# Ordering of the gpsimd prologue: context hi/lo splits and the first query spread

A Trainium2 kernel in raw Bass, reviewed for correctness before it was run.

## The reference

~~~python
import numpy as np
import jax
import jax.numpy as jnp
def _softmax(x, axis=-1):
    return jax.nn.softmax(x, axis=axis)
def _gelu(x):
    return jax.nn.gelu(x, approximate=True)
def _silu(x):
    return jax.nn.silu(x)
def _sigmoid(x):
    return jax.nn.sigmoid(x)
def _layernorm(x, axis=-1, eps=1e-05):
    m = jnp.mean(x, axis=axis, keepdims=True)
    v = jnp.var(x, axis=axis, keepdims=True)
    return (x - m) / jnp.sqrt(v + eps)
def _scatter_add(tgt, idx, src, axis=0):
    return tgt.at[idx].add(src)
def _segment_sum(src, seg, n):
    return jax.ops.segment_sum(src, seg, n)
kernel_name = 'mk_perceiver_d1_seqx_r4_b5f8c8'
def setup_inputs(seed: int=0):
    np.random.seed(seed)
    _w = jnp.asarray
    def _rec_inputs():
        import jax
        import jax.numpy as jnp
        _rk = jax.random.key(seed)
        x = 7.22e-05 + 1 * jax.random.normal(jax.random.fold_in(_rk, 1), (64, 32, 256), jnp.float32)
        _lenS = 32 - jax.random.randint(jax.random.fold_in(_rk, 7), (64,), 0, max(1, 32 // 4) + 1, jnp.int32)
        _lenS2 = 257 - jax.random.randint(jax.random.fold_in(_rk, 8), (64,), 0, max(1, 257 // 4) + 1, jnp.int32)
        _ctx_768P = jax.random.normal(jax.random.fold_in(_rk, 11), (64, 16, 192), jnp.float32)
        _ctx_768c = jax.random.dirichlet(jax.random.fold_in(_rk, 511), 0.3 * jnp.ones((16,), jnp.float32), (64, 257))
        _ctx_768t = jnp.einsum('bsk,bkd->bsd', _ctx_768c, _ctx_768P)
        _ctx_768t = _ctx_768t * jax.lax.rsqrt(jnp.mean(jnp.square(_ctx_768t)) + 1e-12) * 0.953939
        ctx_768 = -0.000191848 + 0.999787 * (_ctx_768t + 0.3 * jax.random.normal(jax.random.fold_in(_rk, 611), (64, 257, 192), jnp.float32))
        return (x, ctx_768)
    x, ctx_768 = _rec_inputs()
    def _L0_xattn_setup():
        import jax, jax.numpy as jnp
        import numpy as np
        NUM_HEADS = 16
        CLAMP = 10000.0
        key = jax.random.key(seed)
        ks = jax.random.split(key, 8)
        B, Nq, Nkv, Cq, Ckv = (4, 512, 512, 256, 192)
        s_q = 1.0 / np.sqrt(Cq)
        s_kv = 1.0 / np.sqrt(Ckv)
        return {'query': jax.random.normal(ks[0], (B, Nq, Cq), jnp.float32), 'key_value': jax.random.normal(ks[1], (B, Nkv, Ckv), jnp.float32), 'Wq': jax.random.normal(ks[2], (Cq, Cq), jnp.float32) * s_q, 'bq': jnp.zeros((Cq,), jnp.float32), 'Wk': jax.random.normal(ks[3], (Ckv, Cq), jnp.float32) * s_kv, 'bk': jnp.zeros((Cq,), jnp.float32), 'Wv': jax.random.normal(ks[4], (Ckv, Cq), jnp.float32) * s_kv, 'bv': jnp.zeros((Cq,), jnp.float32), 'Wo': jax.random.normal(ks[5], (Cq, Cq), jnp.float32) * s_q, 'bo': jnp.zeros((Cq,), jnp.float32)}
    _L0_xattn_all = _L0_xattn_setup()
    _L0_xattn_in = {k: v for k, v in _L0_xattn_all.items() if k in ('Wq', 'bq', 'Wk', 'bk', 'Wv', 'bv', 'Wo', 'bo')}
    del _L0_xattn_all
    def _L0_attn_setup():
        import jax, jax.numpy as jnp
        import numpy as np
        T, B, H = (256, 32, 256)
        key = jax.random.key(seed)
        k1, k2, k3, k4 = jax.random.split(key, 4)
        s = 1.0 / np.sqrt(H)
        return {'inputs': jax.random.normal(k1, (T, B, H), dtype=jnp.float32), 'W': jax.random.normal(k2, (H, H), dtype=jnp.float32) * s, 'proj': jax.random.normal(k3, (H,), dtype=jnp.float32) * s, 'concat_w': jax.random.normal(k4, (H, 2 * H), dtype=jnp.float32) * s, 'concat_b': jnp.zeros((H,), dtype=jnp.float32)}
    _L0_attn_all = _L0_attn_setup()
    _L0_attn_in = {k: v for k, v in _L0_attn_all.items() if k in ('W', 'proj', 'concat_w', 'concat_b')}
    del _L0_attn_all
    def _L0_ffn_setup():
        import jax, jax.numpy as jnp
        import numpy as np
        TOP_K = 2
        EPS = 1e-09
        key = jax.random.key(seed)
        ks = jax.random.split(key, 6)
        B, T, D, H, E = (4, 512, 256, 512, 8)
        x = jax.random.normal(ks[0], (B, T, D), dtype=jnp.float32)
        Wg = jax.random.normal(ks[1], (E, D), dtype=jnp.float32) * 0.02
        W1 = jax.random.normal(ks[2], (E, 2 * H, D), dtype=jnp.float32) * 0.02
        b1 = jax.random.normal(ks[3], (E, 2 * H), dtype=jnp.float32) * 0.02
        Wo = jax.random.normal(ks[4], (D, H), dtype=jnp.float32) * 0.02
        bo = jax.random.normal(ks[5], (D,), dtype=jnp.float32) * 0.02
        return {'x': x, 'Wg': Wg, 'W1': W1, 'b1': b1, 'Wo': Wo, 'bo': bo}
    _L0_ffn_all = _L0_ffn_setup()
    _L0_ffn_in = {k: v for k, v in _L0_ffn_all.items() if k in ('Wg', 'W1', 'b1', 'Wo', 'bo')}
    del _L0_ffn_all
    return {'x': x, 'ctx_768': ctx_768, 'L0_xattn_Wq': _L0_xattn_in['Wq'], 'L0_xattn_bq': _L0_xattn_in['bq'], 'L0_xattn_Wk': _L0_xattn_in['Wk'], 'L0_xattn_bk': _L0_xattn_in['bk'], 'L0_xattn_Wv': _L0_xattn_in['Wv'], 'L0_xattn_bv': _L0_xattn_in['bv'], 'L0_xattn_Wo': _L0_xattn_in['Wo'], 'L0_xattn_bo': _L0_xattn_in['bo'], 'L0_attn_W': _L0_attn_in['W'], 'L0_attn_proj': _L0_attn_in['proj'], 'L0_attn_concat_w': _L0_attn_in['concat_w'], 'L0_attn_concat_b': _L0_attn_in['concat_b'], 'L0_ffn_Wg': _L0_ffn_in['Wg'], 'L0_ffn_W1': _L0_ffn_in['W1'], 'L0_ffn_b1': _L0_ffn_in['b1'], 'L0_ffn_Wo': _L0_ffn_in['Wo'], 'L0_ffn_bo': _L0_ffn_in['bo']}
def reference(x, ctx_768, L0_xattn_Wq, L0_xattn_bq, L0_xattn_Wk, L0_xattn_bk, L0_xattn_Wv, L0_xattn_bv, L0_xattn_Wo, L0_xattn_bo, L0_attn_W, L0_attn_proj, L0_attn_concat_w, L0_attn_concat_b, L0_ffn_Wg, L0_ffn_W1, L0_ffn_b1, L0_ffn_Wo, L0_ffn_bo):
    import jax
    import jax.numpy as jnp
    def _L0_xattn_ref(query, key_value, Wq, bq, Wk, bk, Wv, bv, Wo, bo):
        import jax, jax.numpy as jnp
        import numpy as np
        NUM_HEADS = 16
        CLAMP = 10000.0
        B, Nq, Cq = query.shape
        Nkv = key_value.shape[1]
        H = NUM_HEADS
        D = Cq // H
        scale = D ** (-0.5)
        q = (query @ Wq + bq).reshape(B, Nq, H, D).transpose(0, 2, 1, 3)
        k = (key_value @ Wk + bk).reshape(B, Nkv, H, D).transpose(0, 2, 1, 3)
        v = (key_value @ Wv + bv).reshape(B, Nkv, H, D).transpose(0, 2, 1, 3)
        attn = jnp.einsum('bhqd,bhkd->bhqk', q, k) * scale
        attn = jnp.clip(attn, -CLAMP, CLAMP)
        attn = jax.nn.softmax(attn, axis=-1)
        attn = jnp.where(jnp.any(jnp.isnan(attn)), jnp.asarray(1.0 / Nkv, attn.dtype), attn)
        x = jnp.einsum('bhqk,bhkd->bqhd', attn, v).reshape(B, Nq, Cq)
        return x @ Wo + bo
    def _L0_attn_ref(inputs, W, proj, concat_w, concat_b):
        import jax, jax.numpy as jnp
        import numpy as np
        T, B, H = (256, 32, 256)
        T_, B_, H_ = inputs.shape
        hp = jnp.tanh(jnp.einsum('sbh,hk->sbk', inputs, W))
        scores = jnp.einsum('sbk,k->sb', hp, proj)
        t_idx = jnp.arange(T_)
        mask = t_idx[None, :] < t_idx[:, None]
        neg = jnp.finfo(scores.dtype).min
        logits = jnp.where(mask[:, :, None], scores[None, :, :], neg)
        attn = jax.nn.softmax(logits, axis=1)
        context = jnp.einsum('tsb,sbh->tbh', attn, inputs)
        cat = jnp.concatenate([inputs, context], axis=-1)
        out = jnp.tanh(jnp.einsum('tbc,hc->tbh', cat, concat_w) + concat_b)
        out = out.at[:2].set(inputs[:2])
        return out
    def _L0_ffn_ref(x, Wg, W1, b1, Wo, bo):
        import jax, jax.numpy as jnp
        import numpy as np
        TOP_K = 2
        EPS = 1e-09
        E = Wg.shape[0]
        gate_logits = jnp.einsum('btd,ed->bte', x, Wg)
        gate_scores = jax.nn.softmax(gate_logits, axis=-1)
        topk_val, topk_idx = jax.lax.top_k(gate_scores, TOP_K)
        topk_val = topk_val / (topk_val.sum(axis=-1, keepdims=True) + EPS)
        comb = (jax.nn.one_hot(topk_idx, E, dtype=x.dtype) * topk_val[..., None]).sum(axis=-2)
        out = jnp.zeros_like(x)
        for e in range(E):
            h = jnp.einsum('btd,hd->bth', x, W1[e]) + b1[e]
            a, b = jnp.split(h, 2, axis=-1)
            g = a * jax.nn.sigmoid(b)
            eo = jnp.einsum('bth,dh->btd', g, Wo) + bo
            out = out + eo * comb[..., e:e + 1]
        return out
    x = x + _L0_xattn_ref(_layernorm(x, axis=-1), ctx_768, L0_xattn_Wq, L0_xattn_bq, L0_xattn_Wk, L0_xattn_bk, L0_xattn_Wv, L0_xattn_bv, L0_xattn_Wo, L0_xattn_bo)
    x = x + _L0_attn_ref(_layernorm(x, axis=-1), L0_attn_W, L0_attn_proj, L0_attn_concat_w, L0_attn_concat_b)
    x = x + _L0_ffn_ref(_layernorm(x, axis=-1), L0_ffn_Wg, L0_ffn_W1, L0_ffn_b1, L0_ffn_Wo, L0_ffn_bo)
    return x
_drawn_inputs = setup_inputs
def setup_inputs(seed=0):
    import zlib
    import numpy as np
    out = dict(_drawn_inputs(seed))
    spreads = {'L0_xattn_bq': (0.0, 0.372),
     'L0_xattn_bk': (0.0, 2.0),
     'L0_xattn_bv': (0.0, 0.1),
     'L0_xattn_bo': (0.0, 0.1),
     'L0_attn_concat_b': (0.0, 0.1)}
    factors = {'L0_ffn_b1': 22.851, 'L0_ffn_bo': 3.647}
    for name, (base, spread) in spreads.items():
        noise = np.random.default_rng([zlib.crc32(name.encode()), seed]).standard_normal(out[name].shape)
        drawn = base * np.exp(spread * noise) if base else spread * noise
        out[name] = jnp.asarray(drawn.astype(out[name].dtype))
    for name, factor in factors.items():
        out[name] = (out[name] * factor).astype(out[name].dtype)
    return out
~~~

## The kernel before

This version failed with a data race:

~~~text
RaceCondition: Serialization hazard (Pool instruction with Q7 core 4 reading SBUF partitions 64-79 then Pool instruction with Q7 core 0 reading SBUF partitions 64-79): the earlier instruction is Pool instruction #15 and engine Pool is only synchronized with Pool instructions through #14 when the current instruction issues; two Q7 cores both reading, or both writing, the same 16 SBUF partitions at the same time can corrupt data and hang the Pool engine (seen on trn2 hardware). Make the Pool engine wait for the earlier instruction's completion before it issues the current one.
Earlier instruction:
I-348 :  PL TensorTensor wait:S[s_qe]>=2 out=[dt.float32@QF_84_set:[[256, 128], [1, 128]]] in=[dt.float32@qT_73_set:[[4096, 128], [2048, 2], [0, 2], [1, 32]], dt.float32@cst_49_set+128:[[659, 128], [0, 2], [1, 2], [0, 32]]] op=AluOpType.mult  update:S[s_qb]++1
Current instruction:
I-350 :  PL TensorTensor wait:S[s_lo]>=3 out=[dt.float32r@hA_92_set+133644:[[2064, 64], [1, 516]]] in=[dt.float32@cx_91_set+133644:[[2064, 64], [1, 516]], dt.float32@hA_92_set+133644:[[2064, 64], [1, 516]]] op=AluOpType.subtract  update:S[s_lo]++1
~~~

Parts that the change does not touch are left out, as marked.

~~~python
from contextlib import ExitStack
import numpy as np
import concourse.bass as bass
from concourse import mybir
ALU = mybir.AluOpType
ACT = mybir.ActivationFunctionType
AX = mybir.AxisListType
F32 = mybir.dt.float32
F32R = mybir.dt.float32r
F16 = mybir.dt.float16
I32 = mybir.dt.int32
T, NQ, C, CK, NK = 64, 32, 256, 192, 257
NKP = 258
VC = 33
NT = T * NQ
NTILE = NT // 128
CLAMP = 10000.0
EPS = 1e-5
NEG = float(np.finfo(np.float32).min)
E, HF = 8, 512
NPAIR = T // 2
NS = 39
BASE = 16512
KB = 1024
C_ID = 0
C_GM = 128
C_OM = 132
C_R = 136
C_MN = 168
C_M01 = 232
C_IOTA = 234
C_U = 242
C_I128 = 370
C_ONE = 498
C_PE = 626
C_TH = 627
C_TOK = 643
C_END = 659
# ... lines 39 to 74 left out
def build(nc, d, out, vx_d, w1_d, y_d, g_d):
    ctx = ExitStack()
    with ctx:
        def sem(name):
            return ctx.enter_context(nc.semaphore(name))
        S4 = ctx.enter_context(nc.psum_tensor("scores", [128, 4, 512], F32))
        B = [S4[:, i, :] for i in range(4)]
        B += [ctx.enter_context(nc.psum_tensor(f"bank{i}", [128, 512], F32)) for i in range(4, 8)]
# ... lines 83 to 115 left out
        OT = put("OT", [128, 2, NT])
# ... lines 117 to 161 left out
        s_ve = sem("s_ve")
        s_qb = sem("s_qb")
        s_s = sem("s_s")
        s_cl = sem("s_cl")
# ... lines 166 to 181 left out
        qT = put("qT", [128, 2, NT])
        xnT = put("xnT", [128, 2, 512])
        wA = put("wA", [128, 2, 2 * C])
        wH = put("wH", [128, 2, 2 * C], F32R)
        wL = put("wL", [128, 2, 2 * C], F32R)
        Wq = put("Wq", [128, 2, C])
        base = put("base", [128, C])
        c256 = put("c256", [128, 2, T])
        PT = put("PT", [128, 2, 2, 4, 128])
        Pm = put("Pm", [128, 2, 4, NK])
        kT = put("kT", [128, 2, 2, NKP])
        QF = put("QF", [128, 2, 2, 2 * NQ])
        Vs = put("Vs", [128, 4, 2, 8, VC])
        vx = put("vx", [T, 2, 4, VC])
        R2 = put("R2", [128, 2, 2 * NQ])
        wst = [put("wst0", [128, 1024])]
        whl = [put("whl0", [128, 2, 1024], F32R)]
        bt = put("bt", [128, C])
        area(139, 207.75)
        cx = put("cx", [128, 2, 2, 2, NKP])
        hA = put("hA", [128, 2, 2, 2, NKP], F32R)
        lA = put("lA", [128, 2, 2, NKP], F32R)
        Vt = put("Vt", [128, T, 4, VC])
        tm = put("tm", [128, 2, 4, VC])
        Os = put("Os", [128, 2, 4, VC])
        Mb = put("Mb", [128, 2, 2, 4, 16])
        rc = put("rc", [128, 2, 4])
        nm = put("nm", [128, 2, 4])
        wst.append(put("wst1", [128, 1024]))
        whl.append(put("whl1", [128, 2, 1024], F32R))
        xa = xb
        gm = cst[:, C_GM:C_GM + 2]
        pO = B[7]
        uses = [(("x",), s_vxe, 1)] + [(("t", 0, k), s_t0e, k + 1) for k in range(2)] + [(("q", 0, m), s_qe, m + 1) for m in range(2)]
        for i in range(-1, T + 1):
            for p in range(2):
                if i + 1 < T:
                    uses += [(("k", i + 1, p), s_ke, 2 * (i + 1) + p + 1)]
                if 1 <= i:
                    uses += [(("p", i - 1, p), s_pte[p], i)]
            if i + 1 < T:
                uses += [(("v", i + 1), s_ve, i + 2)]
            if i == 0:
                uses += [(("b",), s_basee, 1)]
            if 0 <= i < 48 and i % 16 == 6:
                uses += [(("t", i // 16 + 1, k), s_t0e, 2 * (i // 16 + 1) + k + 1) for k in range(2)]
            if 0 <= i < 48 and i % 16 == 7:
                uses += [(("q", i // 16 + 1, m), s_qe, 2 * (i // 16 + 1) + m + 1) for m in range(2)]
        spot = {u[0]: n for n, u in enumerate(uses)}
        def held(*key):
            return B[4 + spot[key] % 3]
        def whalves(n):
            if n == 0:
                return [WaR[:, w, :, :].rearrange("p k n -> p (k n)") for w in range(2)]
            return [WcR[:, w, n - 1, :] for w in range(2)]
        with nc.Block() as block:
            @block.sync
            def _(sp):
                def load_x(g):
                    sp.dma_start(xa[:, 4 * g:4 * g + 4, :],
                                 d["x"].rearrange("(n a) b c -> (a b) n c", a=4)[:, 4 * g:4 * g + 4, :]
                                 ).then_inc(s_x[g], 16)
                xd = d["x"].rearrange("(n a) b c -> (a b) n c", a=4)
                sp.dma_start(xa[:, 0:2, :], xd[:, 0:2, :]).then_inc(s_xa, 16)
                sp.dma_start(xa[:, 2:4, :], xd[:, 2:4, :]).then_inc(s_x[0], 16)
                sp.dma_start(cst[:, :], d["cst"]).then_inc(s_c, 16)
                sp.dma_start(wA[:, 0, C:2 * C], d["Wv"][0:128, :]).then_inc(s_w, 16)
                sp.dma_start(wA[0:64, 1, C:2 * C], d["Wv"][128:192, :]).then_inc(s_w, 16)
                sp.dma_start(c256[:, 0, :], d["c256"][0:128, :]).then_inc(s_c6, 16)
                sp.dma_start(c256[0:64, 1, :], d["c256"][128:192, :]).then_inc(s_c6, 16)
                sp.dma_start(Wq[:, :, :], d["Wq"].rearrange("(k p) n -> p k n", p=128)).then_inc(s_c, 16)
                sp.dma_start(bcol[:, :], d["bcol"]).then_inc(s_c, 16)
                def load_ctx(j):
                    if j >= 2:
                        sp.wait_ge(s_lo, 2 * (j - 1))
                    s = s_cx[j % 2]
                    src = d["ctxT"]
                    sp.dma_start(cx[:, j % 2, 0, :, :], src[2 * j:2 * j + 2, 0:128, :].rearrange("b p n -> p b n")).then_inc(s, 16)
                    for h in range(2):
                        sp.dma_start(cx[64 * h:64 * h + 64, j % 2, 1, :, :],
                                     src[2 * j:2 * j + 2, 128:192, :].rearrange("b p n -> p b n")).then_inc(s, 16)
                load_ctx(1)
                sp.dma_start(Wo[:, :, :], d["xWo"].rearrange("(k p) n -> p k n", p=128)).then_inc(s_w3, 16)
                sp.dma_start(bcc[:, :, :], bcast(d["brow"], 128)).then_inc(s_w3, 16)
                sp.dma_start(R2[:, :, :], d["r2"]).then_inc(s_w3, 16)
                load_ctx(2)
                sp.wait_ge(s_vxe, 1)
                sp.wait_ge(s_v1, 2)
                sp.dma_start(vx_d, vx[:, :, :, :].rearrange("p a b c -> p (a b c)")).then_inc(s_vd, 16)
                sp.wait_ge(s_vd, 16)
                def load_tails(c):
                    for h in range(2):
                        sp.dma_start(Vt[64 * h:64 * h + 64, 16 * c:16 * c + 16, :, :].rearrange("p t a b -> p t (a b)"),
                                     bass.AP(tensor=vx_d.tensor, offset=16 * c * 8 * VC + h * 4 * VC,
                                             ap=[[0, 64], [8 * VC, 16], [1, 4 * VC]])).then_inc(s_vt[c], 16)
                def load_piece(q):
                    if q >= 2:
                        sp.wait_ge(w_l, q - 1)
                    sp.dma_start(wst[q % 2][:, :], d["W1T"][q // 2, 128 * (q % 2):128 * (q % 2) + 128, :]
                                 ).then_inc(w_d[q % 2], 16)
                def store_split(q):
                    sp.wait_ge(w_l, q + 1)
                    sp.dma_start(w1_d[q // 2, :, :, q % 2, :], whl[q % 2][:, :, :].bitcast(F32)).then_inc(w_s[q % 2], 16)
                load_tails(0)
                load_x(1)
                xbd = d["x"].rearrange("t (n b) c -> b t n c", b=2)
                for j in range(3, NPAIR):
                    load_ctx(j)
                    if 0 <= j - 8 < 2 * E:
                        store_split(j - 8)
                    if 0 <= j - 6 < 2 * E:
                        load_piece(j - 6)
                    if j in (5, 12, 20):
                        load_tails((5, 12, 20).index(j) + 1)
                    if j in (7, 15):
                        load_x((7, 15).index(j) + 2)
                    if j == 3:
                        sp.wait_ge(s_wl, 1)
                        sp.dma_start(wA[:, 0, :].rearrange("p (k n) -> p k n", k=2),
                                     d["aW"].rearrange("(k p) n -> p k n", p=128)).then_inc(s_w2, 16)
                        sp.dma_start(wA[:, 1, :], d["cwT"][0:128].rearrange("p k n -> p (k n)")).then_inc(s_w2, 16)
                        sp.dma_start(WgT[:, :, :], d["WgT"].rearrange("(k p) n -> p k n", p=128)).then_inc(s_w2, 16)
                    if j == 10:
                        sp.wait_ge(s_wsd, 4)
                        sp.dma_start(wA[:, 0, :], d["cwT"][128:256].rearrange("p k n -> p (k n)")).then_inc(s_ws, 16)
                    if j == 22:
                        sp.wait_ge(s_t0, 8)
                        sp.dma_start(xb[0:64, :, :], xbd[0]).then_inc(s_xb, 16)
                        sp.dma_start(xb[64:128, :, :], xbd[1]).then_inc(s_xb, 16)
            @block.gpsimd
            def _(g):
                g.memset(epw[:, 0, :], EPS).then_inc(s_ep, 1)
                g.memset(epw[:, 1, :], -0.5).then_inc(s_ep, 1)
                g.memset(vx[:, :, :, 32:33], 1.0).then_inc(s_v1, 1)
                g.memset(Vs[:, :, :, :, 32:33], 1.0).then_inc(s_v1, 1)
                def rstd(c):
                    k = slice(4 * c, 4 * c + 4)
                    g.wait_ge(s_mv, 4 * c + 4)
                    if c == 0:
                        g.wait_ge(s_ep, 2)
                    g.tensor_tensor(rs[:, k], mv[:, k, 1], epw[:, 0, k], ALU.add).then_inc(s_ep, 1)
                    g.wait_ge(s_ep, 3 + c)
                    g.tensor_tensor(rs[:, k], rs[:, k], epw[:, 1, k], ALU.pow).then_inc(s_rs, 1)
                    g.wait_ge(s_rs, c + 1)
                def wlow(n, h):
                    g.wait_ge(s_wsh, n + 1)
                    hi, lo = whalves(n)
                    c = slice(256 * h, 256 * h + 256)
                    g.tensor_tensor(lo[:, c], wA[:, n % 2, c], hi[:, c].bitcast(F32), ALU.subtract).then_inc(s_wsd, 1)
                    g.wait_ge(s_wsd, 2 * n + h + 1)
                rstd(0)
                def split(j, n):
                    b = j % 2
                    if n == 0:
                        g.wait_ge(s_cx[b], 48 * (j // 2 + 1))
                        g.wait_ge(s_v, 2 * (j - 1))
                    if n == 2 and j < 2:
                        g.wait_ge(s_cx[b], 48)
                    if n < 2:
                        g.tensor_scalar(hA[:, b, n, :, :], cx[:, b, n, :, :], 1.0, 1.0, ALU.mult, ALU.mult
                                        ).then_inc(s_hi, 1)
                    elif n == 2:
                        g.wait_ge(s_hi, 2 * j + 2)
                        g.tensor_tensor(lA[:, b, :, :], cx[:, b, 0, :, :], hA[:, b, 0, :, :].bitcast(F32), ALU.subtract
                                        ).then_inc(s_lo, 1)
                    else:
                        g.wait_ge(s_lo, 2 * j + 1)
                        g.tensor_tensor(hA[64:128, b, 1, :, :], cx[64:128, b, 1, :, :],
                                        hA[64:128, b, 1, :, :].bitcast(F32), ALU.subtract).then_inc(s_lo, 1)
                        g.wait_ge(s_lo, 2 * j + 2)
                def spread(i):
                    if i % 16 == 0:
                        g.wait_ge(s_qe, 2 * (i // 16) + 2)
                    if i >= 2:
                        g.wait_ge(s_s, 2 * (i - 1))
                    g.tensor_tensor(QF[:, i % 2, :, :].rearrange("p m (h q) -> p m h q", h=2),
                                    qT[:, :, NQ * i:NQ * i + NQ].unsqueeze(2).broadcast_to([128, 2, 2, NQ]),
                                    gm.unsqueeze(1).unsqueeze(3).broadcast_to([128, 2, 2, NQ]), ALU.mult
                                    ).then_inc(s_qb, 1)
                def tailpart(i):
                    g.wait_ge(s_ex, 4 * i + 4)
                    if i % 16 == 0:
                        g.wait_ge(s_vt[i // 16], 32)
                    if i >= 2:
                        g.wait_ge(s_oa, i - 1)
                    g.tensor_tensor(tm[:, i % 2, :, :], Vt[:, i, :, :],
                                    Pm[:, i % 2, :, NK - 1].unsqueeze(2).broadcast_to([128, 4, VC]), ALU.mult
                                    ).then_inc(s_tm, 1)
                def norm(i):
                    g.wait_ge(s_rc, i + 1)
                    if i >= 2:
                        g.wait_ge(s_o, i)
                    g.tensor_tensor(Mb[:, i % 2, :, :, :],
                                    Os[:, i % 2, :, 0:32].rearrange("p g (h c) -> p h g c", h=2),
                                    rc[:, i % 2, :].unsqueeze(1).unsqueeze(3).broadcast_to([128, 2, 4, 16]), ALU.mult
                                    ).then_inc(s_m, 1)
                split(0, 2)
                split(0, 3)
                split(1, 2)
                spread(0)
                split(1, 3)
                for i in range(T + 2):
                    if i + 1 < T:
                        spread(i + 1)
                    if 1 <= i <= T:
                        tailpart(i - 1)
                    j, n = (i + 3) // 2 if i % 2 else (i + 2) // 2, 0 if i % 2 else 2
                    go = 2 <= j < NPAIR
                    if go:
                        split(j, n)
                    if i >= 2:
                        norm(i - 2)
                    if go:
                        if n == 2:
                            g.wait_ge(s_m, i - 1)
                        split(j, n + 1)
                    q = (i - 9) // 2
                    if i % 2 and 0 <= q < 2 * E:
                        g.wait_ge(w_h, q + 1)
                        g.tensor_tensor(whl[q % 2][:, 1, :], wst[q % 2][:, :], whl[q % 2][:, 0, :].bitcast(F32),
                                        ALU.subtract).then_inc(w_l, 1)
                    if i % 16 == 2 and i < 48:
                        rstd(i // 16 + 1)
                    if i in (10, 12, 14, 16, 30, 32):
                        m = (10, 12, 14, 16, 30, 32).index(i)
                        wlow(m // 2, m % 2)
                    if i == 47:
                        g.wait_ge(s_xb, 32)
                        g.wait_ge(s_basee, 1)
                    if 47 <= i < 47 + NTILE:
                        m = i - 47
                        g.tensor_tensor(xb[:, m, :], xb[:, m, :], base[:, :], ALU.add).then_inc(s_xbb, 1)
                        g.wait_ge(s_xbb, m + 1)
            @block.vector
            def _(v):
                def stats(c):
                    if c == 0:
                        v.wait_ge(s_xa, 16)
                    else:
                        v.wait_ge(s_x[c], 16)
                    for n in range(4 * c, 4 * c + 4):
                        if n == 2:
                            v.wait_ge(s_x[0], 16)
                        v.bn_stats(st[:, n, :], xa[:, n, :]).then_inc(s_st, 1)
                    for n in range(4 * c, 4 * c + 4):
                        v.wait_ge(s_st, n + 1)
                        v.bn_aggr(mv[:, n, :], st[:, n, :]).then_inc(s_mv, 1)
                def xnorm(c):
                    v.wait_ge(s_mv, 4 * c + 4)
                    v.wait_ge(s_rs, c + 1)
                    for n in range(4 * c, 4 * c + 4):
                        v.tensor_scalar(xa[:, n, :], xa[:, n, :], mv[:, n, 0:1], rs[:, n:n + 1],
                                        ALU.subtract, ALU.mult).then_inc(s_xn, 1)
                def qevac(c):
                    for m in range(2):
                        v.wait_ge(s_q, 2 * c + m + 1)
                        v.tensor_scalar(qT[:, m, 512 * c:512 * c + 512], held("q", c, m)[:, :], bcol[:, m:m + 1], 0.25,
                                        ALU.add, ALU.mult).then_inc(s_qe, 1)
                v.memset(PT[:, 0, 0, :, :], 1.0).then_inc(s_fill, 1)
                stats(0)
                xnorm(0)
                v.wait_ge(s_wh, 1)
                v.tensor_tensor(wL[:, :, :], wA[:, :, :], wH[:, :, :].bitcast(F32), ALU.subtract).then_inc(s_wl, 1)
                v.wait_ge(s_vx, 1)
                v.wait_ge(s_v1, 1)
                v.tensor_copy(vx[:, :, :, 0:32], held("x")[0:T, 0:C].rearrange("p (a g c) -> p a g c", g=4, a=2)
                              ).then_inc(s_vxe, 1)
                qevac(0)
                def base_row():
                    v.wait_ge(s_base, 1)
                    v.tensor_tensor(base[:, :], held("b")[:, 0:C], bcc[:, 0, :], ALU.add).then_inc(s_basee, 1)
                def clip(i, p):
                    v.wait_ge(s_s, 2 * i + p + 1)
                    if i >= 2:
                        v.wait_ge(s_t, 2 * (i - 2) + p + 1)
                        v.wait_ge(s_tm, i - 1)
                    v.tensor_scalar(Pm[:, i % 2, 2 * p:2 * p + 2, :], S4[:, 2 * p:2 * p + 2, 0:NK], -CLAMP, CLAMP,
                                    ALU.max, ALU.min).then_inc(s_cl, 1)
                def negmax(i, p):
                    v.wait_ge(s_cl, 2 * i + p + 1)
                    v.tensor_reduce(nm[:, i % 2, 2 * p:2 * p + 2], Pm[:, i % 2, 2 * p:2 * p + 2, :], AX.X, ALU.max,
                                    negate=True).then_inc(s_nm, 1)
                def ptevac(i):
                    v.wait_ge(s_t, 2 * i + 2)
                    if i >= 2:
                        v.wait_ge(s_o, i - 1)
                    v.tensor_copy(PT[:, i % 2, 1, :, :].rearrange("p a b -> p (a b)"), held("p", i, 1)[:, :]
                                  ).then_inc(s_pte[1], 1)
                def total(i):
                    v.wait_ge(s_o, i + 1)
                    v.wait_ge(s_tm, i + 1)
                    if i >= 2:
                        v.wait_ge(s_m, i - 1)
                    v.tensor_tensor(Os[:, i % 2, :, :].rearrange("p a b -> p (a b)"), pO[:, 0:4 * VC],
                                    tm[:, i % 2, :, :].rearrange("p a b -> p (a b)"), ALU.add).then_inc(s_oa, 1)
                def recip(i):
                    v.wait_ge(s_oa, i + 1)
                    v.reciprocal(rc[:, i % 2, :], Os[:, i % 2, :, 32]).then_inc(s_rc, 1)
                def otevac(i):
                    v.wait_ge(s_o, i + 2)
                    v.tensor_copy(OT[:, :, :].rearrange("p m (b t) -> p m b t", t=T)[:, :, :, i],
                                  pO[:, 256:320].rearrange("p (m q) -> p m q", m=2)).then_inc(s_ote, 1)
                def bias_rows():
                    v.wait_ge(s_w3, 16 * 3)
                    v.tensor_copy(oneR[:, :], cst[:, C_ONE:C_ONE + 128])
                    v.tensor_copy(bR[:, 0:C], bcc[:, 1, :]).then_inc(s_br, 1)
                    v.wait_ge(s_br, 1)
                    v.tensor_tensor(bt[:, :], bcc[:, 1, :], bR[:, 0:C].bitcast(F32), ALU.subtract).then_inc(s_br, 1)
                    v.wait_ge(s_br, 2)
                    v.tensor_scalar(bR[:, C:2 * C], bR[:, 0:C].bitcast(F32), ident[:, 0:1], None, ALU.mult
                                    ).then_inc(s_br, 1)
                    v.wait_ge(s_br, 3)
                    v.scalar_tensor_tensor(out=bR[:, 0:C], in0=bt[:, :], scalar=ident[:, 1:2],
                                           in1=bR[:, C:2 * C].bitcast(F32), op0=ALU.mult, op1=ALU.add).then_inc(s_br, 1)
                    v.wait_ge(s_br, 4)
                    v.tensor_copy(bR[:, C:2 * C], bR[:, 0:C].bitcast(F32)).then_inc(s_br, 1)
                for i in range(T + 3):
                    if i < T:
                        for p in range(2):
                            clip(i, p)
                            negmax(i, p)
                    if 2 <= i < T + 2:
                        total(i - 2)
                        recip(i - 2)
                    if i >= 3:
                        otevac(i - 3)
                    if 1 <= i <= T:
                        ptevac(i - 1)
                    if i == 1:
                        base_row()
                    if i < 48:
                        c = i // 16 + 1
                        if i % 16 == 2:
                            stats(c)
                        if i % 16 == 4:
                            xnorm(c)
                        if i % 16 == 7:
                            qevac(c)
                    if i == 20:
                        bias_rows()
            @block.scalar
            def _(a):
                def qchunk(c):
                    for k in range(2):
                        a.wait_ge(s_t0, 2 * c + k + 1)
                        if c:
                            a.wait_ge(s_q, 2 * c)
                        a.activation(xnT[:, k, :], held("t", c, k)[:, :], ACT.Copy).then_inc(s_t0e, 1)
                def highs(j):
                    a.wait_ge(s_cx[j], 48)
                    for n in range(2):
                        a.activation(hA[:, j, n, :, :], cx[:, j, n, :, :], ACT.Copy).then_inc(s_hi, 1)
                src = d["ctxT"][0:2]
                a.dma_start(cx[:, 0, 0, :, :], src[:, 0:128, :].rearrange("b p n -> p b n")).then_inc(s_cx[0], 16)
                for h in range(2):
                    a.dma_start(cx[64 * h:64 * h + 64, 0, 1, :, :], src[:, 128:192, :].rearrange("b p n -> p b n")
                                ).then_inc(s_cx[0], 16)
                a.dma_start(wA[:, 0, 0:C], d["Wk"][0:128, :]).then_inc(s_w, 16)
                a.dma_start(wA[0:64, 1, 0:C], d["Wk"][128:192, :]).then_inc(s_w, 16)
                a.dma_start(wA[64:128, 1, 0:C], d["Wk"][128:192, :]).then_inc(s_w, 16)
                a.dma_start(wA[64:128, 1, C:2 * C], d["Wv"][128:192, :]).then_inc(s_w, 16)
                highs(0)
                a.wait_ge(s_w, 16 * 6)
                a.activation(wH[:, :, :], wA[:, :, :], ACT.Copy).then_inc(s_wh, 1)
                qchunk(0)
                highs(1)
                def kevac(i, m):
                    a.wait_ge(s_k, 2 * i + m + 1)
                    if i >= 2:
                        a.wait_ge(s_s, 2 * (i - 1))
                    a.activation(kT[:, i % 2, m, :], held("k", i, m)[:, 0:NKP], ACT.Identity, bias=bcol[:, 2 + m:3 + m]
                                 ).then_inc(s_ke, 1)
                def vevac(i):
                    a.wait_ge(s_v, i + 1)
                    if i == 0:
                        a.wait_ge(s_v1, 2)
                    if i >= 4:
                        a.wait_ge(s_o, i - 3)
                    a.activation(Vs[:, i % 4, :, :, 0:32],
                                 held("v", i)[:, :].rearrange("p (c g e) -> p c g e", c=2, g=8), ACT.Copy
                                 ).then_inc(s_ve, 1)
                def ptevac(i):
                    a.wait_ge(s_t, 2 * i + 1)
                    if i >= 2:
                        a.wait_ge(s_o, i - 1)
                    a.activation(PT[:, i % 2, 0, :, :].rearrange("p a b -> p (a b)"), held("p", i, 0)[:, :], ACT.Copy
                                 ).then_inc(s_pte[0], 1)
                def exps(i, g):
                    a.wait_ge(s_nm, 2 * i + g // 2 + 1)
                    a.activation(Pm[:, i % 2, g, :], Pm[:, i % 2, g, :], ACT.Exp, bias=nm[:, i % 2, g:g + 1]
                                 ).then_inc(s_ex, 1)
                for i in range(-1, T + 1):
                    if 0 <= i < T:
                        exps(i, 0)
                        exps(i, 1)
                    if i + 1 < T:
                        kevac(i + 1, 0)
                    if 1 <= i:
                        ptevac(i - 1)
                    if i + 1 < T:
                        kevac(i + 1, 1)
# ... lines 583 to 600 left out
            def _(t):
# ... lines 602 to 645 left out
                def scores(i):
                    t.wait_ge(s_qb, i + 1)
                    t.wait_ge(s_ke, 2 * i + 2)
                    if i:
# ... lines 650 to 704 left out
                for k in range(2):
                    K = 128 - 64 * k
# ... lines 707 to 752 left out
        L = put("L", [128, 4, 64])
        sm = put("sm", [128, 3, 4])
        Ab = put("Ab", [128, 4, 128])
        AT = put("AT", [128, 4, 128])
# ... lines 757 to 1612 left out
def kernel(**inputs):
# ... lines 1614 to 1642 left out
    d = {k: nc.dram_tensor("in_" + k, v.shape, F32, kind="ExternalInput").ap() for k, v in arrays.items()}
    out = nc.dram_tensor("out", [T, NQ, C], F32, kind="ExternalOutput").ap()
    vx_d = nc.dram_tensor("vx_d", [T, 8 * VC], F32, kind="Internal").ap()
    w1_d = nc.dram_tensor("w1_d", [E, 128, 2, 2, 1024], F32, kind="Internal").ap()
    y_d = nc.dram_tensor("y_d", [NT, C], F32, kind="Internal").ap()
    g_d = nc.dram_tensor("g_d", [NS * 128, HF], F32, kind="Internal").ap()
# ... lines 1649 to 1652 left out
~~~

## The change

The prologue on the gpsimd queue interleaves the hi/lo splitting of the first two context pairs with the spread of the first query block into `QF`. The split of the upper 64 partitions runs on a partition range that other Q7 cores serve in full-width instructions. The change makes the queue wait on `s_qb` for the first spread to complete before that half-width split issues. The main loop already does this with its wait on `s_m`.

~~~diff
--- before.py
+++ after.py
@@ -378,8 +378,9 @@
                 split(0, 2)
                 split(0, 3)
                 split(1, 2)
                 spread(0)
+                g.wait_ge(s_qb, 1)
                 split(1, 3)
                 for i in range(T + 2):
                     if i + 1 < T:
                         spread(i + 1)
~~~

## The check

The check is the build for the chip, then a run in the instruction-level simulator with its race detector on. The run must end, and the outputs must be finite and agree with the reference within bounds. The ways it can end:

A. it passes
B. a data race: two accesses to the same memory (SBUF, PSUM or DRAM) that nothing orders, a PSUM bank conflict among them
C. a semaphore race: a wait that different increments can meet, or an increment or clear that is not ordered with a wait and can change what the wait sees
D. deadlock or hang: instructions wait on each other for ever, whether the build finds the cycle, the simulator stops, or the run times out
E. NaN or inf turns up in an output or on the way
F. wrong values: finite, but they differ from the reference by more than the check allows
G. a read of memory that was never written or still holds another tile's data, or an access out of bounds
H. the build refuses the kernel: no space, an operand or instruction that the hardware rules do not allow, or a check of the builder such as low-precision accumulation
I. the chip stops the program with an error

## The review, before the run

**The reported hazard.** `split(1, 3)` works on `hA[64:128, ...]`. The message shows Q7 core 0 reading partitions 64-79 for it, while the full-width `spread(0)` uses core 4 there. The Trainium skill's GPSIMD page says consecutive Pool instructions are no barrier between cores, so a semaphore wait is needed. Before the change, the last wait ahead of `split(1, 3)` was `s_lo >= 3`. That covers `split(1, 2)`, instruction #14, but not `spread(0)`, instruction #15.

**The new wait.** `spread(0)` is the first instruction to raise `s_qb` (`.then_inc(s_qb, 1)`). In the code shown only `spread` raises it, so `g.wait_ge(s_qb, 1)` can be met only by `spread(0)` completing. Pool is then synchronized through #15, and nothing issues between that and the split. There is no ambiguous increment.

**Deadlock.** The wait is on Pool's own preceding instruction. `split(1, 3)` already stood behind `spread(0)` and its `s_qe >= 2` in queue order. No new cross-engine edge appears, only latency.

**Other half-width splits.**
- `split(0, 3)` waits `s_lo >= 1`, the completion of `split(0, 2)`, which is the instruction directly before it. Safe.
- In the loop, `split(j, 3)` occurs at even `i` from 2 to 60, with `j = (i + 2) // 2`. The order is `spread(i+1)`, `tailpart(i-1)`, `split(j, 2)`, `norm(i-2)`, then `g.wait_ge(s_m, i - 1)`.
- `norm(i-2)` raises `s_m` to exactly `i - 1`: 1 at `i = 2`, 59 at `i = 60`. It is the last Pool instruction before the split, so its completion covers spread and tailpart too. This relies on each core taking instructions in order, which matches the "through #14" wording of the detector.
- At `i = 0`, `j = 1` and `go` is false. Odd `i` gives `n = 0`, whose two splits are full width.
- The W1 subtract on odd trips carries no Pool wait of its own, but the next trip's `s_m` wait comes after it.

**Direction after the split.** Every `n == 3` call ends with `g.wait_ge(s_lo, 2 * j + 2)`. The counts are 2, 4, 6 and so on, two per pair, all from Pool. The next full-width instruction therefore cannot overlap it. `rstd`, `wlow` and the `xb` additions follow that wait and wait for themselves.

**Other Pool instructions.** The `vx` memset covers partitions 0-63 from partition 0, so its cores match the full-width mapping. The remaining first-phase instructions shown cover all 128 partitions.

**Buffers.**
- `hA` high to low: `split(j, 2)` waits `s_hi >= 2j + 2`. Scalar's `highs` supply counts 1-4. Pool's own raises begin at `split(2, 0)`, after the `s_hi >= 4` wait in `split(1, 2)`. Ordered.
- `hA`/`lA` reuse: `s_v >= 2 * (j - 1)` means every context of pair `j - 2` has had its V product. Safe.
- `cx` reuse: `load_ctx(j)` waits `s_lo >= 2 * (j - 1)`, so both splits of pair `j - 2` are done. Safe.
- `QF`: `spread(i)` waits `s_s >= 2 * (i - 1)`, so the scores of `i - 2` are finished. Safe.
- `tm`, `Os`, `rc`, `Mb`: guarded by `s_oa`, `s_m` and `s_o` at distance two. Counts agree.

**Values.** No operand, shape or arithmetic changes. The split stays high plus remainder in `F32R`, so accuracy is what the design already had.

**Least trust.** Most of the tensor engine's waits and the whole second phase are not shown, and the earlier run stopped in the prologue. A half-width Pool instruction there, or an unrelated hazard, could still appear. In the visible code the loop copy of this hazard is the one that could fail next, and `g.wait_ge(s_m, i - 1)` closes it.

Chances: A 0.86, B 0.07, C 0.01, D 0.02, E 0.01, F 0.02, G 0.005, H 0.005, I 0.00.

Forecast: A

## The result

The version deadlocked.

~~~text
DeadlockException: Deadlock detected!
simulate(): machine quiescent with 10 timeline(s) still parked — deadlock:
  core 0 I-1313: parked on SemWait { wait: SyncWait { sync_type: semaphore, id: 150, ant_name: Some("s_t"), wait_mode: sem_ge_imm, wait_value: Some(2), wait_reg: None }, receive_overhead_ns: 7 }
  core 0 I-1315: parked on DeviceAcquire { device: Engine { engine: DVE, component: WAIT_STAGE }, role: OTHER, parts: DeviceParts { mask: 65535, mode: 0 } }
  core 0 I-1318: parked on DeviceAcquire { device: Engine { engine: DVE, component: WAIT_STAGE }, role: OTHER, parts: DeviceParts { mask: 65535, mode: 0 } }
  core 0 I-140: parked on SemWait { wait: SyncWait { sync_type: semaphore, id: 126, ant_name: Some("s_lo"), wait_mode: sem_ge_imm, wait_value: Some(6), wait_reg: None }, receive_overhead_ns: 0 }
  core 0 I-2890: parked on SemWait { wait: SyncWait { sync_type: semaphore, id: 141, ant_name: Some("s_k"), wait_mode: sem_ge_imm, wait_value: Some(6), wait_reg: None }, receive_overhead_ns: 4 }
  core 0 I-366: parked on SemWait { wait: SyncWait { sync_type: semaphore, id: 149, ant_name: Some("s_ex"), wait_mode: sem_ge_imm, wait_value: Some(8), wait_reg: None }, receive_overhead_ns: 35 }
  core 0 I-368: parked on DeviceAcquire { device: Engine { engine: Pool, component: WAIT_STAGE }, role: OTHER, parts: DeviceParts { mask: 65535, mode: 0 } }
  core 0 I-370: parked on DeviceAcquire { device: Engine { engine: Pool, component: WAIT_STAGE }, role: OTHER, parts: DeviceParts { mask: 65535, mode: 0 } }
  core 0 I-372: parked on DeviceAcquire { device: Engine { engine: Pool, component: WAIT_STAGE }, role: OTHER, parts: DeviceParts { mask: 65535, mode: 0 } }
  core 0 I-4325: parked on SemWait { wait: SyncWait { sync_type: semaphore, id: 136, ant_name: Some("s_basee"), wait_mode: sem_ge_imm, wait_value: Some(1), wait_reg: None }, receive_overhead_ns: 12 }
  Core 0: PE waits for DVE, DVE waits for PE.
  Core 0: PE is stuck at I-4325 (EventSemaphore, just before kernel.py:638): s_basee (Sem136) is 0 and must be >= 1. DVE I-1315 (TensorTensor, kernel.py:453) would add 1, but comes 1 instruction after I-1313, where DVE is stuck.
  Core 0: DVE is stuck at I-1313 (TensorCopy, kernel.py:469): s_t (Sem150) is 1 and must be >= 2. PE I-4336 (Matmult, kernel.py:665) would add 1, but comes 10 instructions after I-4325, where PE is stuck; 126 more instructions would add to it.
[cut]
~~~

## The repair

A later version passed the same check. Against the failing version:

~~~diff
--- before.py
+++ after.py
@@ -502,19 +502,19 @@
                             clip(i, p)
                             negmax(i, p)
                     if 2 <= i < T + 2:
                         total(i - 2)
                         recip(i - 2)
                     if i >= 3:
                         otevac(i - 3)
                     if 1 <= i <= T:
                         ptevac(i - 1)
-                    if i == 1:
+                    if i == 0:
                         base_row()
                     if i < 48:
                         c = i // 16 + 1
                         if i % 16 == 2:
                             stats(c)
                         if i % 16 == 4:
                             xnorm(c)
                         if i % 16 == 7:
                             qevac(c)
~~~

## Why

**The fault.** The vector queue and the tensor queue each hold back the thing the other needs. Two printed pieces form the cycle: the bank order in `uses` and the order of two calls in the vector loop. The added `g.wait_ge(s_qb, 1)` is in neither.

**Bank order.** `held` gives use number n the bank `B[4 + spot[key] % 3]`. Counting `uses`:
- `x` is 0, the two `t` uses are 1-2, and the two `q` uses are 3-4.
- Trip -1 adds k(0,0) 5, k(0,1) 6 and v(0) 7.
- Trip 0 adds k(1,0) 8, k(1,1) 9, v(1) 10 and `("b",)` 11.
- Trip 1 adds k(2,0) 12, p(0,0) 13, k(2,1) 14 and p(0,1) 15.

Uses 11 and 14 both leave remainder 2, so k(2,1) takes over the bank of `b`. The entry `(("b",), s_basee, 1)` names what must come first, `s_basee >= 1`. Use 14 stands before use 15 in that list.

**Vector order.** In trip i = 1, `ptevac(i - 1)` stands before `base_row()`. `ptevac(0)` executes `v.wait_ge(s_t, 2 * i + 2)` with i = 0, that is `s_t >= 2`. In the code shown only `base_row` raises `s_basee`.

**The cycle.**
- The tensor engine (PE) finishes p(0,0), so `s_t` is 1. It then stops at I-4325 for `s_basee >= 1`. The matmul I-4336, which would make `s_t` 2, is 10 instructions later in its queue.
- The vector engine (DVE) stops at I-1313, the `TensorCopy` that waits `s_t >= 2`. I-1315, the `TensorTensor` that raises `s_basee`, follows it.

The counts agree. One `s_t` increment is done, I-4336 is the next, and "126 more instructions would add to it" makes 128, which is two for each of 64 trips. So I-4336 ends p(0,1).

Scalar is parked on `s_k >= 6`, which is `kevac(2, 1)`: k(2,1) was never produced. Pool waits `s_ex >= 8`, which is `tailpart(1)` in trip 2. Sync waits `s_lo >= 6`, which is `load_ctx(4)`. These three are downstream of the cycle.

**Origin.** The change touches only Pool, so the same vector and tensor order stood in the version before. That version stopped at a Pool race in the prologue and never got this far. The race report does not recur, Pool reached trip 2, and the passing version keeps the new wait. That line did its own job.

**The repair.** `if i == 0:` in place of `if i == 1:` moves `base_row()` into trip 0. It now precedes `ptevac(0)` in the vector queue, so `s_basee` no longer depends on `s_t`.

Visible code gives no new cycle. `b` takes the bank of use 8, k(1,0). That is released by `kevac(1, 0)`, which stands behind `exps(0, 0)` and `exps(0, 1)`. Their one wait, `s_nm >= 1`, is met by `negmax(0, 0)`, which precedes `base_row()` in trip 0.

This is a cure, since the dependency is gone and the later version passed. Calling `base_row()` before `ptevac` within trip 1 would break the same edge (not run).

**Not settled.** The text at kernel.py:638 is left out. That its wait guards k(2,1) is inferred from `uses` and from Scalar's parked wait.

## On a chip

It would hang on a chip too: both queues hold their waits in a fixed order, so no timing can satisfy either. The Trainium skill's "Debugging Trainium Hangs" page lists an unsatisfiable set of semaphore waits among the causes of kernel hangs; the cycle itself rests on the code and the tool message, and no chip run is shown.

## The review in hindsight

The review was right about the race: the new wait orders the Pool split behind `spread(0)`, and the run went past it.

The step that went wrong is the deadlock paragraph: "No new cross-engine edge appears, only latency." That is true of the added line, but it was used to close deadlock for the whole kernel, with 0.02 left for D. The earlier run had stopped in the prologue, so the order of calls in trip 1 had not been tried. The review said under least trust that the run stopped early and that "an unrelated hazard" could still appear, but in the visible code it then singled out only the loop copy of the Pool race.

Its buffer list covers `hA`, `cx`, `QF`, `tm` and others, but not the three PSUM banks shared through `held`. The tensor engine's waits are left out, yet `uses` prints the order of the bank uses and the semaphore that frees each one. Listing uses 11 to 15 shows k(2,1) needing `s_basee` before p(0,1). Setting that beside `ptevac(i - 1)` followed by `if i == 1: base_row()` gives the cycle before any run, provided the left-out tensor code follows that list.

## What to carry to other kernels

When a change removes an error that stopped an early run, treat all code after that point as untested, and review its order as if it were new. For banks handed out in rotation, write out the use list with numbers, find which use takes over each bank, and check that the engine which frees the bank does not first wait on something queued behind the new use. A one-off step placed late in another engine's loop trip is a good place to start.
